# A change to a kernel

A Trainium2 kernel in raw Bass. Each change is traced through the code before it is run; then its result is given, and at the end why.

## The inputs

From the reference program:

~~~python
kernel_name = 'mk_conv_attn_hybrid_d2_conv_nhwc256_r4_432037'
~~~

The reference program's inputs, by name, type and shape:

~~~text
x: float32 [4, 16, 16, 64]
L0_conv_offset_w: float32 [3, 3, 64, 27]
L0_conv_offset_b: float32 [1, 1, 1, 27]
L0_conv_dcn_weight: float32 [64, 64, 3, 3]
L1_attn_w_qkv: float32 [768, 64]
L1_attn_w_out: float32 [64, 256]
L1_attn_b_out: float32 [64]
L1_attn_w1: float32 [256, 64]
L1_attn_wv: float32 [256, 64]
L1_attn_w2: float32 [64, 256]
L1_attn_ln1_g: float32 [64]
L1_attn_ln1_b: float32 [64]
L1_attn_ln2_g: float32 [64]
L1_attn_ln2_b: float32 [64]
L1_ffn_U_i: float32 [64, 64]
L1_ffn_V_i: float32 [64, 64]
L1_ffn_b_i: float32 [64]
L1_ffn_U_f: float32 [64, 64]
L1_ffn_V_f: float32 [64, 64]
L1_ffn_b_f: float32 [64]
L1_ffn_U_c: float32 [64, 64]
L1_ffn_V_c: float32 [64, 64]
L1_ffn_b_c: float32 [64]
L1_ffn_U_o: float32 [64, 64]
L1_ffn_V_o: float32 [64, 64]
L1_ffn_b_o: float32 [64]
~~~

## The kernel

This version passes the check below. Parts that the changes do not touch are left out, as marked.

~~~python
from contextlib import ExitStack
import numpy as np
import concourse.bass as bass
from concourse import mybir
F32 = mybir.dt.float32
BF16 = mybir.dt.bfloat16
ALU = mybir.AluOpType
ACT = mybir.ActivationFunctionType
AX = mybir.AxisListType
P = 128
B, SIDE, C = 4, 16, 64
N = SIDE * SIDE
TAPS = 9
OFFS = 3 * TAPS
OFFS2 = 2 * OFFS
ZC = TAPS * C // 2
HALVES = N // P
NHEADS, HD = 8, 32
HG = NHEADS * HD // P
HPG = NHEADS // HG
DFF = 256
FT = DFF // P
TT = 32
NT = N // TT
STEPS = TT
HC = C // 2
RING = 2 * STEPS
HATS_AT = 3
FIRST = EXP_TABLE = -3
QUERIES = -2
BLOCKS = (-2, -1, 0, 2)
HEADS = (12, 20)
GELU_TABLE = 19
PROJECT = 20
PROJECTED = 21
WIDEN = 22
GELU = 23
NARROW = 25
NARROWED = 26
STATS = (22, 26, 28)
AGGR = (23, 26, 28)
CENTRED = (24, 27)
SCALED = (24, 28, 29)
CELL_INPUT = 30
CELL_READY = 31
LEAD = 32
OUT_LAG = 1
GN_EPS = LN_EPS = 1e-5
COLS_LOAD = 4608
COLS_GROUPS = 4096
COLS_LN = 5632
COLS_TURN = 256
COLS_TURNED = 2048
NS_STEP = 820
NS_FILL = 54
NS_TABLE = 900
MOST = 3 * 512
COLS_EARLY = 512
NS_SCORES, NS_TURN, NS_WEIGH, NS_QUERIES = 535, 274, 290, 480
NS_PROJECT, NS_WIDEN, NS_NARROW, NS_INPUT, NS_PRELOAD, NS_STATES = 430, 545, 420, 140, 600, 210
K_ID, K_PAIR = 0, P
K_BASE = K_PAIR + P
K_GRID = K_BASE + HALVES * TAPS * 2
K_END = K_GRID + SIDE
CW_OW, CW_OB = 0, TAPS * OFFS2
CW_END = CW_OB + 1
AW_QKV, AW_OUT, AW_W1, AW_WV = 0, 768, 768 + HG * C, 768 + HG * C + DFF
AW_W2 = AW_WV + DFF
AW_BO = AW_W2 + FT * C
AW_END = AW_BO + 1
LW_V, LW_U, LW_END = 0, 3 * C, 6 * C
VEC_BO, VEC_G1, VEC_B1, VEC_G2, VEC_B2 = range(5)
def hybrid_kernel(nc, x_fm2, x_fm, conv_w, dcn_w, attn_w, lstm_w, vecs, consts, out):
    ctx = ExitStack()
    with ctx:
        def sb(name, shape, dt=F32):
            return ctx.enter_context(nc.sbuf_tensor(name, shape, dt))
        def bank(name):
            return ctx.enter_context(nc.psum_tensor(name, [P, 512], F32))
        def sem(name):
            return ctx.enter_context(nc.semaphore(name))
        X2 = sb("X2", [P, 2, N])
        X = sb("X", [C, B, N])
        CW = sb("CW", [P, CW_END])
        DW = sb("DW", [P, 2, TAPS * C])
        AW = sb("AW", [P, AW_END])
        LW = sb("LW", [C + 1, LW_END])
        VEC = sb("VEC", [P, 5, C])
        K = sb("K", [P, K_END])
# ... lines 90 to 93 left out
        OW = CW[:, CW_OW:CW_OB].rearrange("p (t o) -> p t o", t=TAPS)
        OB = CW[0:OFFS2, CW_OB:CW_OB + 1]
# ... lines 96 to 101 left out
        XN = sb("XN", [P, 2, SIDE + 2, SIDE + 2])
        XC = sb("XC", [P, 2, N])
        OM = sb("OM", [OFFS2, 2, N])
        POS = sb("POS", [P, 2, B, TAPS, HALVES])
        MK = sb("MK", [P, B, TAPS, HALVES])
        HAT = sb("HAT", [P, 2, B, TAPS, HALVES, SIDE])
        A = sb("A", [P, 4, HALVES, N])
        AT = sb("AT", [P, 4, 2, HALVES, P])
        Z = sb("Z", [P, 2, B, TAPS, C])
# ... lines 111 to 115 left out
        Y = sb("Y", [P, NT, C])
        YB = sb("YB", [P, NT, C])
        TB = sb("TB", [P, NT, C])
        YF = sb("YF", [P, B, N])
        KF = sb("KF", [P, HG, B, N])
        V = sb("V", [P, B, HALVES, NHEADS * HD])
        QB = sb("QB", [P, HG, B, HPG, TT])
        nmax = sb("nmax", [P, 2])
        rinv = sb("rinv", [P, 2])
        E = sb("E", [P, 2, N])
        ET = sb("ET", [P, 2, HALVES, P])
        O = sb("O", [P, HG, TT, B])
        AY = sb("AY", [P, P])
        R1 = sb("R1", [P, C])
        R2 = sb("R2", [P, C])
        X1 = sb("X1", [P, C])
        GE = sb("GE", [P, FT, P])
        FF = sb("FF", [P, FT, P])
        st = sb("st", [P, 3, 6])
        mv = sb("mv", [P, 3, 2])
        rs = sb("rs", [P, 3, 1])
        half_neg = sb("half_neg", [P, NT])
        T1 = sb("T1", [P, NT, C])
        LN3 = sb("LN3", [P, C])
        XT = sb("XT", [C + 1, NT, TT, B])
        VW = sb("VW", [P, 3, C])
        UW = sb("UW", [C + 1, 3, C])
        H = sb("H", [P, RING, B])
        SA = sb("SA", [C, 2, B, 3])
        TO = sb("TO", [C, B])
        OUT = sb("OUT", [P, 2, C])
        FB = sb("FB", [P, 512], BF16)
        banks = [bank(f"bank{i}") for i in range(8)]
        b_misc, b_om, b_omt = banks[0], banks[1], banks[2]
        b_z = banks[3:8] + banks[0:1]
        b_at = banks[1:4]
        b_cv = banks[4:6]
        b_t0 = (banks[0], banks[6])
        b_c0, b_c1, b_cs, b_s0, b_s1, b_et, b_pv, b_t = banks
        b_cell = [b_c0, b_c1]
        b_s = [b_s0, b_s1]
        b_v = [b_t, b_c0, b_c1, b_pv]
        rsum = [b_s[i][:, N:N + 1] for i in range(2)]
        CS = b_cs[C:P, 0:3 * B].rearrange("p (b q) -> p b q", q=3)
        TC = b_cs[C:P, 3 * B:4 * B]
        ld_x, ld_x1, ld_cw, ld_dw, ld_aw, ld_lw, ld_k, ld_v, zeroed, fb_zero, cs_zero = (sem(n) for n in (
            "ld_x", "ld_x1", "ld_cw", "ld_dw", "ld_aw", "ld_lw", "ld_k", "ld_v", "zeroed", "fb_zero", "cs_zero"))
        v_link = sem("v_link")
        p_link = sem("p_link")
        gn_sent, gn_avg, gn_var, gn_rs, xn_done, xc_done = (sem(n) for n in (
            "gn_sent", "gn_avg", "gn_var", "gn_rs", "xn_done", "xc_done"))
        om_mm, om_low, om_sb, omt_done, mask_act, dist, hat_abs, hat_act = (sem(n) for n in (
            "om_mm", "om_low", "om_sb", "omt_done", "mask_act", "dist", "hat_abs", "hat_act"))
        z_mm, z_sb, a_done, at_mm, at_sb, cv_mm, t0f_done = (sem(n) for n in (
            "z_mm", "z_sb", "a_done", "at_mm", "at_sb", "cv_mm", "t0f_done"))
        t0_mm, t0_sb, ln0_st, ln0_mv, ln0_rs, y_done, yt_mm, yf_done = (sem(n) for n in (
            "t0_mm", "t0_sb", "ln0_st", "ln0_mv", "ln0_rs", "y_done", "yt_mm", "yf_done"))
        k_mm, k_sb, v_mm, v_sb, yb_done = (sem(n) for n in ("k_mm", "k_sb", "v_mm", "v_sb", "yb_done"))
        q_mm, q_done, s_mm, s_max, e_done, e_inv, e_norm, et_mm, et_sb, pv_mm, o_done = (sem(n) for n in (
            "q_mm", "q_done", "s_mm", "s_max", "e_done", "e_inv", "e_norm", "et_mm", "et_sb", "pv_mm", "o_done"))
        yf_mm = sem("yf_mm")
        y_mm, r_done, ay_done, h_mm, ge_done, ff_done, ff_mm, t_mv, t_rs, t1_done, ln3_done, xt_mm, xt_done = (
            sem(n) for n in ("y_mm", "r_done", "ay_done", "h_mm", "ge_done", "ff_done", "ff_mm", "t_mv",
                             "t_rs", "t1_done", "ln3_done", "xt_mm", "xt_done"))
        centred, x1_done = sem("centred"), sem("x1_done")
        st_done = sem("st_done")
        tp_link = sem("tp_link")
        lw_done, ig_mm, o_mm, gates, o_gate, u_done, cell, tanh_c, h_done = (sem(n) for n in (
            "lw_done", "ig_mm", "o_mm", "gates", "o_gate", "u_done", "cell", "tanh_c", "h_done"))
        out_mm, out_add, stored = (sem(n) for n in ("out_mm", "out_add", "stored"))
        block = ctx.enter_context(nc.Block())
        GROUPS = [(b, k) for b in range(B) for k in range(TAPS)]
        UNITS = [(hg, b) for hg in range(HG) for b in range(B)]
        NU = len(UNITS)
        LAST = NT * STEPS
        def start(m):
            return m * STEPS - LEAD
        def at(g):
            return [(m, g - start(m)) for m in range(NT) if FIRST <= g - start(m) < LEAD]
        def leaving(g):
            m, o = divmod(g - OUT_LAG, STEPS)
            return m - 1 if o == 0 and 1 <= m <= NT else None
        VALUES_AT = (QUERIES, QUERIES + 1, 0, 1)
        VALUES_OUT_AT = (QUERIES, QUERIES + 1, 2, 3)
        SCORES_AT = [2 * u for u in range(NU)]
        EXP_AT = [2 * u + 1 for u in range(NU)]
        SUM_AT = [2 * u + 2 for u in range(NU)]
        TURN_AT = [2 * u + 3 for u in range(NU)]
        TURNED_AT = [2 * u + 4 for u in range(NU)]
        WEIGH_AT = [2 * u + 5 for u in range(NU)]
        EVERY = range(start(0) + FIRST, LAST + OUT_LAG + 2)
        def gate_out(m, gate, rows, cols):
            half, place = ((0, 0), (0, P), (C, 0))[gate]
            return b_cell[m % 2][half + rows.start:half + rows.stop, place + cols.start:place + cols.stop]
        @block.sync
        def _(sp):
            sp.dma_start(X2[:], x_fm2).then_inc(ld_x, 16)
            sp.dma_start(CW[:], conv_w).then_inc(ld_cw, 16)
            sp.dma_start(DW[:], dcn_w).then_inc(ld_dw, 16)
            sp.dma_start(AW[:], attn_w).then_inc(ld_aw, 16)
            sp.dma_start(VEC[:], vecs.rearrange("(o v) c -> o v c", o=1).to_broadcast([P, 5, C])).then_inc(ld_v, 16)
            for m in range(NT):
                sp.wait_ge(out_add, m + 1)
                if m >= 1:
                    sp.wait_ge(stored, 16 * m)
                sp.dma_start(out[m], OUT[:, m % 2, :]).then_inc(stored, 16)
            sp.wait_ge(stored, NT * 16)
        @block.gpsimd
        def _(pool):
            def link(ins, n=[0]):
                n[0] += 1
                ins.then_inc(p_link, 1)
                pool.wait_ge(p_link, n[0])
            nc.gpsimd.memset(XN[:], 0.0).then_inc(zeroed, 1)
            nc.gpsimd.memset(half_neg[:], -0.5).then_inc(zeroed, 1)
            nc.gpsimd.memset(H[:], 0.0).then_inc(zeroed, 1)
            nc.gpsimd.memset(VW[:], 0.0).then_inc(zeroed, 1)
            nc.gpsimd.memset(XT[:], 1.0).then_inc(zeroed, 1)
            nc.gpsimd.memset(SA[:], 1.0).then_inc(zeroed, 1)
            nc.gpsimd.memset(YF[:], 0.0).then_inc(zeroed, 1)
            nc.gpsimd.memset(AY[:], 0.0).then_inc(zeroed, 1)
            nc.gpsimd.memset(QB[:], 0.0).then_inc(zeroed, 1)
            pool.wait_ge(zeroed, 9)
            nc.gpsimd.memset(SA[:, 0, :, 0], 0.0).then_inc(zeroed, 1)
            pool.wait_ge(gn_var, 1)
            link(nc.gpsimd.tensor_scalar(gvar[:], gvar[:], GN_EPS, None, ALU.add))
            nc.gpsimd.tensor_tensor(grs[:, :, 0], gvar[:, :, 0], half_neg[:, 0:2], ALU.pow).then_inc(gn_rs, 1)
            pool.wait_ge(ld_lw, 16)
            for g, s in ((0, 0.5), (1, 1.0), (2, 0.5)):
                nc.gpsimd.tensor_scalar(VW[0:C, g, :], LW[0:C, LW_V + C * g:LW_V + C * (g + 1)], 0.5 * s, None,
                                        ALU.mult).then_inc(lw_done, 1)
                nc.gpsimd.tensor_scalar(UW[:, g, :], LW[:, LW_U + C * g:LW_U + C * (g + 1)], s, None,
                                        ALU.mult).then_inc(lw_done, 1)
            for i in range(2):
                half = slice(4 * i, 4 * i + 4)
                pool.wait_ge(ln0_mv, 4 * (i + 1))
                link(nc.gpsimd.tensor_scalar(rs0[:, half, 0], mv0[:, half, 1], LN_EPS, None, ALU.add))
                nc.gpsimd.tensor_tensor(rs0[:, half, 0], rs0[:, half, 0], half_neg[:, half], ALU.pow).then_inc(ln0_rs, 1)
            pool.wait_ge(ld_v, 16)
            pool.wait_ge(t0_sb, 2)
            nc.gpsimd.tensor_tensor(TB[:], T0[:], VEC[:, VEC_B2:VEC_B2 + 1, :].to_broadcast([P, NT, C]),
                                    ALU.add).then_inc(yb_done, 1)
            pool.wait_ge(y_done, NT)
            nc.gpsimd.tensor_tensor(YB[:], Y[:], VEC[:, VEC_BO:VEC_BO + 1, :].to_broadcast([P, NT, C]),
                                    ALU.add).then_inc(yb_done, 1)
            def inverse_root(m, j):
                i = 3 * m + j + 1
                pool.wait_ge(t_mv, i)
                nc.gpsimd.tensor_scalar(rs[:, j, :], mv[:, j, 1:2], LN_EPS, None, ALU.add).then_inc(tp_link, 1)
                pool.wait_ge(tp_link, i)
                nc.gpsimd.tensor_tensor(rs[:, j, :], rs[:, j, :], half_neg[:, 0:1], ALU.pow).then_inc(t_rs, 1)
            def normalised(m, u):
                i = NU * m + u
                pool.wait_ge(e_inv, i + 1)
                nc.gpsimd.tensor_scalar(E[:, i % 2, :], E[:, i % 2, :], rinv[:, i % 2:i % 2 + 1], 1.0, ALU.mult, ALU.mult
                                        ).then_inc(e_norm, 1)
            for g in EVERY:
                for m, o in at(g):
                    if m > 0 and o in SUM_AT:
                        normalised(m, SUM_AT.index(o))
                    if o in AGGR:
                        inverse_root(m, AGGR.index(o))
        @block.tensor
        def _(pe):
            def fill(cols, idle):
                while cols >= 128:
                    n = min(cols, 512)
                    nc.tensor.matmul(idle[:, 0:n], FB[:, 0:P], FB[:, 0:n], start=True, stop=True)
                    cols -= n
            pe.wait_ge(fb_zero, 1)
            fill(COLS_LOAD, banks[7])
            pe.wait_ge(ld_k, 16)
            pe.wait_ge(gn_sent, 2)
            nc.tensor.matmul(b_misc[:, 0:4], pair, gme[:].rearrange("p j s -> p (j s)"),
                             start=True, stop=True).then_inc(gn_avg, 1)
            fill(COLS_GROUPS, banks[7])
            pe.wait_ge(ld_cw, 16)
# ... lines 293 to 299 left out
            def z(i):
                b, pt = divmod(i, 2)
                if i >= 3:
                    pe.wait_ge(z_sb, 2 * (i - 2))
                for m in range(2):
                    nc.tensor.matmul(b_z[2 * (i % 3) + m][:, 0:ZC],
                                     XC[:, b // 2, P * pt:P * (pt + 1)], DW[:, b % 2, ZC * m:ZC * (m + 1)],
                                     start=True, stop=True).then_inc(z_mm, 1)
            pe.wait_ge(ld_dw, 16)
            pe.wait_ge(xc_done, 2)
# ... lines 310 to 319 left out
            def turn(g):
                pe.wait_ge(a_done, g + 1)
                if g == 0:
                    pe.wait_ge(dist, 1)
                if g >= 3:
                    pe.wait_ge(at_sb, g - 2)
                for pt in range(2):
                    for h in range(HALVES):
                        q = 2 * pt + h
                        mm = nc.tensor.transpose(b_at[g % 3][:, P * q:P * (q + 1)],
                                                 A[:, g % 4, h, P * pt:P * (pt + 1)], ident)
                mm.then_inc(at_mm, 1)
            def gather(g):
                b, k = GROUPS[g]
                pe.wait_ge(at_sb, g + 1)
                if g == 0:
                    pe.wait_ge(z_sb, 4 * B)
                if k == 0 and b >= 2:
                    pe.wait_ge(t0f_done, 2 * (b - 1))
                for pt in range(2):
                    mm = nc.tensor.matmul(b_cv[b % 2][C * pt:C * (pt + 1), 0:N], Z[:, pt, b, k, :],
                                          AT[:, g % 4, pt, :, :], start=(k == 0), stop=(k == TAPS - 1))
                mm.then_inc(cv_mm, 1)
# ... lines 343 to 361 left out
            pe.wait_ge(ld_aw, 16)
            pe.wait_ge(zeroed, 10)
            pe.wait_ge(yf_done, 2)
            for i in range(4):
                hg, m = divmod(i, 2)
                nc.tensor.matmul(banks[3 + i][:], AW[:, AW_QKV + 256 + P * hg:AW_QKV + 256 + P * (hg + 1)],
                                 YF[:, 2 * m:2 * m + 2, :], start=True, stop=True).then_inc(k_mm, 1)
            def values(b):
                if b == 3:
                    pe.wait_ge(k_sb, 4)
                for h in range(HALVES):
                    mm = nc.tensor.matmul(b_v[b][:, 256 * h:256 * (h + 1)], YF[:, b, P * h:P * (h + 1)],
                                          AW[:, AW_QKV + 512:AW_QKV + 768], start=True, stop=True)
                mm.then_inc(v_mm, 1)
            def queries(m):
                if m >= 1:
                    pe.wait_ge(et_sb, NU * m)
                else:
                    pe.wait_ge(k_sb, 3)
                for hg in range(HG):
                    mm = nc.tensor.matmul(b_et[:, P * hg:P * (hg + 1)], AW[:, AW_QKV + P * hg:AW_QKV + P * (hg + 1)],
                                          YF[:, :, TT * m:TT * (m + 1)], start=True, stop=True)
                mm.then_inc(q_mm, 1)
            def scores(m, u):
                hg, b = UNITS[u]
                i = NU * m + u
                if b == 0:
                    pe.wait_ge(q_done, NU * m + HPG * (hg + 1))
                if i >= 2:
                    pe.wait_ge(e_inv, i - 1)
                else:
                    pe.wait_ge(k_sb, 4)
                nc.tensor.matmul(b_s[i % 2][:, 0:N], QB[:, hg, b, :, :].rearrange("p h t -> p (h t)"), KF[:, hg, b, :],
                                 start=True, stop=True).then_inc(s_mm, 1)
            def turn_probs(m, u):
                i = NU * m + u
                if u == 0:
                    pe.wait_ge(q_done, NU * (m + 1))
                elif i >= 1:
                    pe.wait_ge(et_sb, i)
                pe.wait_ge(e_norm, i + 1)
                for h in range(HALVES):
                    mm = nc.tensor.transpose(b_et[:, P * h:P * (h + 1)], E[:, i % 2, P * h:P * (h + 1)], ident)
                mm.then_inc(et_mm, 1)
            def weigh(m, u):
# ... lines 407 to 409 left out
                if i < B:
                    pe.wait_ge(v_sb, B)
                if u == 0 and m >= 1:
                    pe.wait_ge(ff_done, m)
                if u == B:
                    pe.wait_ge(o_done, HG * m + 1)
                for half in range(HALVES):
                    for h in range(HPG):
                        r = slice(HD * h, HD * (h + 1))
                        c = slice(P * hg + HD * h, P * hg + HD * (h + 1))
                        mm = nc.tensor.matmul(b_pv[r, P * hg + TT * b:P * hg + TT * (b + 1)], V[:, b, half, c],
                                              ET[:, i % 2, half, TT * h:TT * (h + 1)], start=(half == 0),
                                              stop=(half == HALVES - 1), skip_group_check=True)
                mm.then_inc(pv_mm, 1)
            def project_turned(m):
                pe.wait_ge(o_done, HG * (m + 1))
                if m >= 1:
                    pe.wait_ge(xt_done, m)
                if m >= 2:
                    pe.wait_ge(out_add, m - 1)
                for hg in range(HG):
                    mm = nc.tensor.matmul(b_t[0:C, 0:P], AW[:, AW_OUT + C * hg:AW_OUT + C * (hg + 1)],
                                          O[:, hg, :, :].rearrange("p t b -> p (t b)"), start=(hg == 0), stop=(hg == HG - 1))
                mm.then_inc(yf_mm, 1)
            def project(m):
                for hg in range(HG):
                    mm = nc.tensor.matmul(b_pv[:, 0:C], O[:, hg, :, :].rearrange("p t b -> p (t b)"),
                                          AW[:, AW_OUT + C * hg:AW_OUT + C * (hg + 1)], start=(hg == 0), stop=(hg == HG - 1))
                mm.then_inc(y_mm, 1)
            def widen(m, part):
                dst = (b_t, b_pv)[part]
                if part == 0:
                    pe.wait_ge(ay_done, m + 1)
                else:
                    pe.wait_ge(r_done, 2 * m + 1)
                for j in range(FT):
                    w = AW_W1 + P * (FT * part + j)
                    mm = nc.tensor.matmul(dst[:, P * j:P * (j + 1)], AW[:, w:w + P], AY[:], start=True, stop=True)
                mm.then_inc(h_mm, 1)
            def narrow(m):
                pe.wait_ge(ff_done, m + 1)
                for j in range(FT):
                    mm = nc.tensor.matmul(b_t[:, 0:C], FF[:, j, :], AW[:, AW_W2 + C * j:AW_W2 + C * (j + 1)],
                                          start=(j == 0), stop=(j == FT - 1))
                mm.then_inc(ff_mm, 1)
            def turn_input(m):
                pe.wait_ge(ln3_done, m + 1)
                nc.tensor.transpose(b_t[0:C, 0:P], LN3[:], ident).then_inc(xt_mm, 1)
            def turn_states(m):
                pe.wait_ge(h_done, STEPS * (m + 1))
                pe.wait_ge(xt_done, min(m + 2, NT))
                r = slice(STEPS * (m % 2), STEPS * (m % 2) + STEPS)
                nc.tensor.transpose(b_t[:, 0:C], H[0:C, r, :].rearrange("p s b -> p (s b)"), ident[0:C, 0:C]
                                    ).then_inc(out_mm, 1)
            def preload(m):
                pe.wait_ge(xt_done, m + 1)
                if m >= 2:
                    pe.wait_ge(gates, STEPS * (m - 1))
                    pe.wait_ge(o_gate, STEPS * (m - 1))
                else:
                    pe.wait_ge(v_sb, B)
                    pe.wait_ge(lw_done, 6)
                    pe.wait_ge(zeroed, 10)
                for gate in range(3):
                    nc.tensor.matmul(gate_out(m, gate, slice(0, C), slice(0, P)), UW[:, gate, :],
                                     XT[:, m, :, :].rearrange("p s b -> p (s b)"), start=(gate != 1), stop=True,
                                     skip_group_check=True)
            def switched(g):
                return any(o in (EXP_TABLE + 1, GELU_TABLE + 1) for _, o in at(g))
            def planned(g):
                ns = 0
                for m, o in at(g):
                    ns += NS_QUERIES * (o == QUERIES) + NS_SCORES * (o in SCORES_AT) + NS_WEIGH * (o in WEIGH_AT)
                    ns += NS_TURN * (o in TURN_AT) + NS_PROJECT * (o in (PROJECT, PROJECTED))
                    ns += NS_WIDEN * (o in (WIDEN, WIDEN + 1)) + NS_NARROW * (o == NARROW)
                    ns += NS_INPUT * (o == CELL_INPUT) + NS_PRELOAD * (o == CELL_READY)
                return ns + NS_STATES * (leaving(g) is not None) - NS_TABLE * switched(g)
            def beside(g):
                for m, o in at(g):
                    if o == CELL_INPUT:
                        turn_input(m)
                    if o == CELL_READY:
                        preload(m)
                    if o == QUERIES:
                        queries(m)
                    if m == 0 and o in VALUES_AT:
                        values(VALUES_AT.index(o))
                    ahead = 2 if m == 0 else 0
# ... lines 498 to 509 left out
                    if o == WIDEN + 1:
                        widen(m, 1)
                    if o == NARROW:
                        narrow(m)
                if leaving(g) is not None:
                    turn_states(leaving(g))
            def gate_sums(m, s, gate):
                for r in (slice(0, HC), slice(HC, C)):
                    mm = nc.tensor.matmul(gate_out(m, gate, r, slice(B * s, B * (s + 1))), VW[0:C, gate, r],
                                          H[0:C, (STEPS * m + s - 1) % RING, :], start=False, stop=True,
                                          skip_group_check=True)
                return mm
            for g in EVERY:
                if 0 <= g < LAST:
                    m, s = divmod(g, STEPS)
                    if g >= 1:
                        pe.wait_ge(h_done, g)
                    gate_sums(m, s, 0)
                    gate_sums(m, s, 1).then_inc(ig_mm, 1)
                    idle = b_cell[(m + 1) % 2]
                    cols = P * ((NS_STEP - planned(g)) // NS_FILL)
                    if not switched(g):
                        cols = min(cols, MOST)
                    if g == LAST - 1:
                        cols = 0
                    gate_sums(m, s, 2).then_inc(o_mm, 1)
                    fill(cols, idle)
                elif start(0) + WEIGH_AT[0] < g < start(0) + CELL_READY:
                    fill(COLS_EARLY if g < start(0) + NARROWED else MOST, b_cell[1])
                beside(g)
        @block.scalar
        def _(act):
# ... lines 542 to 549 left out
            def z_out(i):
                b, pt = divmod(i, 2)
                for m in range(2):
                    act.wait_ge(z_mm, 2 * i + m + 1)
                    nc.scalar.copy(Z[:, pt, b, :, :].rearrange("p k f -> p (k f)")[:, ZC * m:ZC * (m + 1)],
                                   b_z[2 * (i % 3) + m][:, 0:ZC]).then_inc(z_sb, 1)
# ... lines 556 to 565 left out
            def hats_abs(b):
                v = HAT[:, :, b, :, :, :].rearrange("p d k h v -> p d (k h v)")
                act.wait_ge(dist, b + 1)
                nc.scalar.activation(v, v, ACT.Abs).then_inc(hat_abs, 1)
            def hats_relu(b):
                v = HAT[:, :, b, :, :, :].rearrange("p d k h v -> p d (k h v)")
                act.wait_ge(hat_abs, b + 1)
                nc.scalar.activation(v, v, ACT.Relu, bias=1.0, scale=-1.0).then_inc(hat_act, 1)
# ... lines 574 to 579 left out
            for g, (b, k) in enumerate(GROUPS):
                if k == HATS_AT and b + 1 < B:
                    hats_abs(b + 1)
                if k == HATS_AT + 2 and b + 1 < B:
                    hats_relu(b + 1)
                act.wait_ge(at_mm, g + 1)
                if g >= 4:
                    act.wait_ge(cv_mm, g - 3)
                nc.scalar.copy(AT[:, g % 4, :, :, :].rearrange("p a h q -> p (a h q)"), b_at[g % 3][:]
                               ).then_inc(at_sb, 1)
            act.wait_ge(zeroed, 10)
            act.wait_ge(t0_mm, 2)
            nc.scalar.copy(T0[:, 4:8, :].rearrange("p n c -> p (n c)"), b_t0[1][:, 0:4 * C]).then_inc(t0_sb, 1)
# ... lines 593 to 603 left out
            def blocks(m, part):
                act.wait_ge(q_mm, m + 1)
                if m >= 1:
                    act.wait_ge(s_mm, NU * m)
                hg = part // 2
                for h in range(2 * (part % 2), 2 * (part % 2) + 2):
                    r = slice(HD * h, HD * (h + 1))
                    nc.scalar.mul(QB[r, hg, :, h, :], b_et[r, P * hg:P * (hg + 1)].rearrange("p (b t) -> p b t", b=B),
                                  HD ** -0.5).then_inc(q_done, 1)
            def exponents(m, u):
                i = NU * m + u
                act.wait_ge(s_max, i + 1)
                if i >= 2:
                    act.wait_ge(et_mm, i - 1)
                nc.scalar.activation(E[:, i % 2, :], b_s[i % 2][:, 0:N], ACT.Exp, bias=nmax[:, i % 2:i % 2 + 1],
                                     accum_out=rsum[i % 2]).then_inc(e_done, 1)
            def turned(m, u):
                i = NU * m + u
                act.wait_ge(et_mm, i + 1)
                if i >= 2:
                    act.wait_ge(pv_mm, i - 1)
                nc.scalar.copy(ET[:, i % 2, :, :].rearrange("p h q -> p (h q)"), b_et[:, 0:N]).then_inc(et_sb, 1)
            def gelu(m):
                act.wait_ge(h_mm, 2 * m + 1)
                nc.scalar.activation(GE[:].rearrange("p j q -> p (j q)"), b_t[:, 0:FT * P], ACT.Gelu).then_inc(ge_done, 1)
            act.wait_ge(zeroed, 10)
            for g in EVERY:
                if 0 <= g < LAST:
                    m, s = divmod(g, STEPS)
                    act.wait_ge(ig_mm, g + 1)
                    nc.scalar.activation(SA[:, 0, :, 1:3].rearrange("p b g -> p g b"),
                                         b_cell[m % 2][0:C, 0:2 * P].rearrange("p (g s b) -> p g s b", g=2, b=B)[:, :, s, :],
                                         ACT.Tanh).then_inc(gates, 1)
                    act.wait_ge(o_mm, g + 1)
                    nc.scalar.activation(TO[:], gate_out(m, 2, slice(0, C), slice(B * s, B * (s + 1))), ACT.Tanh
                                         ).then_inc(o_gate, 1)
                    act.wait_ge(cell, g + 1)
                    nc.scalar.activation(TC, CS[:, :, 2], ACT.Tanh, scale=0.5).then_inc(tanh_c, 1)
                for m, o in at(g):
                    if o == EXP_TABLE:
                        nc.scalar.preload_act_table(ACT.Exp)
                    if o in BLOCKS:
                        blocks(m, BLOCKS.index(o))
                    if m == 0 and o in VALUES_OUT_AT[2:]:
                        b = VALUES_OUT_AT.index(o)
                        act.wait_ge(v_mm, b + 1)
                        nc.scalar.copy(V[:, b, :, :].rearrange("p h d -> p (h d)"), b_v[b][:]).then_inc(v_sb, 1)
# ... lines 651 to 659 left out
        def _(dve):
            def link(ins, n=[0]):
                n[0] += 1
                ins.then_inc(v_link, 1)
                dve.wait_ge(v_link, n[0])
# ... lines 665 to 673 left out
            link(nc.vector.tensor_tensor(gsq[:], gmv[:, :, 0:1], gmv[:, :, 0:1], ALU.mult))
            nc.vector.tensor_tensor(gme[:, :, 1:2], gsq[:], gmv[:, :, 1:2], ALU.add).then_inc(gn_sent, 1)
            dve.wait_ge(gn_avg, 1)
            link(nc.vector.tensor_copy(gmv[:].rearrange("p j s -> p (j s)"), b_misc[:, 0:4]))
            link(nc.vector.tensor_tensor(gsq[:], gmv[:, :, 0:1], gmv[:, :, 0:1], ALU.mult))
            nc.vector.tensor_tensor(gvar[:], gmv[:, :, 1:2], gsq[:], ALU.subtract).then_inc(gn_var, 1)
            dve.wait_ge(zeroed, 10)
            dve.wait_ge(gn_rs, 1)
            for j in range(2):
# ... lines 683 to 685 left out
            for j in range(2):
                dve.wait_ge(om_low, j + 1)
                nc.vector.tensor_tensor(OM[:, j, :], b_om[C:C + OFFS2, N * j:N * (j + 1)], OM[:, j, :], ALU.add
                                        ).then_inc(om_sb, 1)
            dve.wait_ge(ld_k, 16)
            dve.wait_ge(omt_done, 1)
            dve.wait_ge(mask_act, 4)
            for i in range(4):
# ... lines 694 to 696 left out
                for bb in range(2):
                    ins = nc.vector.tensor_tensor(POS[:, :, 2 * j + bb, :, h].rearrange("p d k -> p k d"),
                                                  src[:, bb], base[:, h], ALU.add)
            link(ins)
            pos = POS[:].rearrange("p d b k h -> p (d b k h)")
            nc.vector.tensor_scalar(MK[:], MK[:], 0.5, 0.5, ALU.mult, ALU.add)
            link(nc.vector.tensor_scalar(pos, pos, 0.0, float(SIDE + 1), ALU.max, ALU.min))
            def distances(b):
                kh = TAPS * HALVES
                p_b = POS[:, :, b, :, :].rearrange("p d k h -> p d (k h)")
                nc.vector.tensor_tensor(HAT[:, :, b, :, :, :].rearrange("p d k h v -> p d (k h) v"),
                                        p_b[:, :, :, None].to_broadcast([P, 2, kh, SIDE]),
                                        grid[:, None, None, :].to_broadcast([P, 2, kh, SIDE]),
                                        ALU.subtract).then_inc(dist, 1)
            def masked(b):
                dve.wait_ge(hat_act, b + 1)
                v = HAT[:, 0, b, :, :, :].rearrange("p k h v -> p (k h) v")
                m = MK[:, b, :, :].rearrange("p k h -> p (k h)")
                link(nc.vector.tensor_tensor(v, v, m[:, :, None].to_broadcast([P, TAPS * HALVES, SIDE]), ALU.mult))
            def sampled(b):
                dve.wait_ge(cv_mm, TAPS * (b + 1))
                if b == 0:
                    dve.wait_ge(ld_x1, 16)
                low, high = (b_cv[b % 2][C * i:C * (i + 1), 0:N].rearrange("p (n t) -> p n t", t=TT) for i in range(2))
                nc.vector.tensor_tensor(T0F[:, :, :, b], low, X[:, b, :].rearrange("p (n t) -> p n t", t=TT), ALU.add
                                        ).then_inc(t0f_done, 1)
                dve.wait_ge(t0f_done, 2 * b + 1)
                nc.vector.tensor_tensor(T0F[:, :, :, b], high, T0F[:, :, :, b], ALU.add).then_inc(t0f_done, 1)
            distances(0)
            distances(1)
            for g, (b, k) in enumerate(GROUPS):
# ... lines 728 to 734 left out
                nc.vector.tensor_tensor(A[:, g % 4, :, :].rearrange("p h (y x) -> p h y x", y=SIDE),
                                        HAT[:, 0, b, k, :, :, None].to_broadcast(sh),
                                        HAT[:, 1, b, k, :, None, :].to_broadcast(sh), ALU.mult).then_inc(a_done, 1)
                if k == 7 and b >= 1:
                    sampled(b - 1)
# ... lines 740 to 759 left out
            def values_out(b):
                dve.wait_ge(v_mm, b + 1)
                nc.vector.tensor_copy(V[:, b, :, :].rearrange("p h d -> p (h d)"), b_v[b][:]).then_inc(v_sb, 1)
            def largest(m, u):
                i = NU * m + u
                dve.wait_ge(s_mm, i + 1)
                nc.vector.tensor_reduce(nmax[:, i % 2:i % 2 + 1], b_s[i % 2][:, 0:N], AX.X, ALU.max, negate=True
                                        ).then_inc(s_max, 1)
            def inverse_sum(m, u):
                i = NU * m + u
                dve.wait_ge(e_done, i + 1)
                if i >= 2:
                    dve.wait_ge(e_norm, i - 1)
                nc.vector.reciprocal(rinv[:, i % 2:i % 2 + 1], rsum[i % 2]).then_inc(e_inv, 1)
            def normalised(m, u):
                i = NU * m + u
                dve.wait_ge(e_inv, i + 1)
                nc.vector.tensor_scalar(E[:, i % 2, :], E[:, i % 2, :], rinv[:, i % 2:i % 2 + 1], None, ALU.mult
                                        ).then_inc(e_norm, 1)
            def heads_out(m, hg):
                dve.wait_ge(pv_mm, NU * m + B * (hg + 1))
                if m >= 1:
                    dve.wait_ge(y_mm, m)
                nc.vector.tensor_copy(O[:, hg, :, :].rearrange("p t b -> p b t"),
                                      b_pv[:, P * hg:P * (hg + 1)].rearrange("p (b t) -> p b t", b=B)).then_inc(o_done, 1)
            def norm_stats(m, j, src):
                nc.vector.bn_stats(st[:, j, :], src).then_inc(st_done, 1)
            def norm_aggr(m, j):
                dve.wait_ge(st_done, 3 * m + j + 1)
                nc.vector.bn_aggr(mv[:, j, :], st[:, j, :]).then_inc(t_mv, 1)
            def norm_apply(m, j, dst, src):
                dve.wait_ge(t_rs, 3 * m + j + 1)
                return nc.vector.tensor_scalar(dst, src, mv[:, j, 0:1], rs[:, j, :], ALU.subtract, ALU.mult)
            def centre(m, j, r, gain):
                dve.wait_ge(t_mv, 3 * m + j + 1)
                nc.vector.scalar_tensor_tensor(out=r, in0=r, scalar=mv[:, j, 0:1], in1=VEC[:, gain, :],
                                               op0=ALU.subtract, op1=ALU.mult).then_inc(centred, 1)
            def scale(m, j, dst, r, bias):
                dve.wait_ge(centred, 2 * m + j + 1)
                dve.wait_ge(t_rs, 3 * m + j + 1)
                return nc.vector.scalar_tensor_tensor(out=dst, in0=r, scalar=rs[:, j, :], in1=bias,
                                                      op0=ALU.mult, op1=ALU.add)
            def beside_gates(g):
                for m, o in at(g):
                    if m == 0 and o in VALUES_OUT_AT[:2]:
                        values_out(VALUES_OUT_AT.index(o))
                    if m == 0 and o == VALUES_OUT_AT[-1] + 3:
                        dve.wait_ge(v_sb, B)
                        nc.vector.memset(CS, 0.0).then_inc(cs_zero, 1)
                    if o in EXP_AT:
                        largest(m, EXP_AT.index(o))
                    if o in HEADS:
                        heads_out(m, HEADS.index(o))
                    if o == PROJECTED:
                        dve.wait_ge(yf_mm, m + 1)
                        nc.vector.tensor_scalar(AY[0:C, :], b_t[0:C, 0:P], AW[0:C, AW_BO:AW_BO + 1], None, ALU.add
                                                ).then_inc(ay_done, 1)
                    if o == WIDEN:
                        dve.wait_ge(y_mm, m + 1)
                        nc.vector.tensor_tensor(R1[:], b_pv[:, 0:C], YB[:, m, :], ALU.add).then_inc(r_done, 1)
                    if o == AGGR[0]:
                        norm_aggr(m, 0)
                    if o == CENTRED[0]:
                        centre(m, 0, R1[:], VEC_G1)
                    if o == SCALED[0]:
                        scale(m, 0, X1[:], R1[:], VEC[:, VEC_B1, :]).then_inc(x1_done, 1)
                    if o == NARROW:
                        dve.wait_ge(ge_done, m + 1)
                        dve.wait_ge(h_mm, 2 * m + 2)
                        nc.vector.tensor_tensor(FF[:].rearrange("p j q -> p (j q)"), b_pv[:, 0:FT * P],
                                                GE[:].rearrange("p j q -> p (j q)"), ALU.mult).then_inc(ff_done, 1)
                    if o == NARROWED:
                        dve.wait_ge(ff_mm, m + 1)
                        dve.wait_ge(x1_done, m + 1)
                        nc.vector.tensor_tensor(R2[:], b_t[:, 0:C], X1[:], ALU.add).then_inc(r_done, 1)
                    if o == STATS[1]:
                        dve.wait_ge(r_done, 2 * m + 2)
                        norm_stats(m, 1, R2[:])
                    if o == CENTRED[1]:
                        centre(m, 1, R2[:], VEC_G2)
                    if o == SCALED[1]:
                        scale(m, 1, T1[:, m, :], R2[:], TB[:, m, :]).then_inc(t1_done, 1)
                    if o == STATS[2]:
                        dve.wait_ge(t1_done, m + 1)
                        norm_stats(m, 2, T1[:, m, :])
                    if o == CELL_READY:
                        dve.wait_ge(xt_mm, m + 1)
                        nc.vector.tensor_copy(XT[0:C, m, :, :].rearrange("p t b -> p (t b)"), b_t[0:C, 0:P]
                                              ).then_inc(xt_done, 1)
                if leaving(g - 1) is not None:
                    m = leaving(g - 1)
                    dve.wait_ge(out_mm, m + 1)
                    if m >= 2:
                        dve.wait_ge(stored, 16 * (m - 1))
                    nc.vector.scalar_tensor_tensor(out=OUT[:, m % 2, :], in0=b_t[:, 0:C], scalar=0.5, in1=T1[:, m, :],
                                                   op0=ALU.mult, op1=ALU.add).then_inc(out_add, 1)
            def beside_tanh(g):
                for m, o in at(g):
                    if o in SUM_AT:
                        inverse_sum(m, SUM_AT.index(o))
                        if m == 0:
                            normalised(m, SUM_AT.index(o))
                    if o == STATS[0]:
                        dve.wait_ge(r_done, 2 * m + 1)
                        norm_stats(m, 0, R1[:])
                    if o == AGGR[1]:
                        norm_aggr(m, 1)
                    if o == AGGR[2]:
                        norm_aggr(m, 2)
                    if o == SCALED[2]:
                        norm_apply(m, 2, LN3[:], T1[:, m, :]).then_inc(ln3_done, 1)
            for g in EVERY:
                cell_step = 0 <= g < LAST
                if cell_step:
                    if g >= 1:
                        dve.wait_ge(h_done, g)
                    else:
                        dve.wait_ge(cs_zero, 1)
                    nc.vector.scalar_tensor_tensor(out=SA[:, 1, :, 2], in0=H[0:C, (g - 1) % RING, :], scalar=0.5,
                                                   in1=CS[:, :, 2], op0=ALU.mult, op1=ALU.mult).then_inc(u_done, 1)
                beside_gates(g)
                if cell_step:
                    dve.wait_ge(gates, g + 1)
                    dve.wait_ge(u_done, g + 1)
                    nc.vector.tensor_tensor_scan(CS.rearrange("p b q -> p (b q)"),
                                                 SA[:, 0, :, :].rearrange("p b q -> p (b q)"),
                                                 SA[:, 1, :, :].rearrange("p b q -> p (b q)"), 0.0,
                                                 op0=ALU.mult, op1=ALU.add).then_inc(cell, 1)
                beside_tanh(g)
                if cell_step:
                    dve.wait_ge(tanh_c, g + 1)
                    dve.wait_ge(o_gate, g + 1)
                    if g % STEPS == 0 and g >= RING:
                        dve.wait_ge(out_mm, g // STEPS - 1)
                    nc.vector.scalar_tensor_tensor(out=H[0:C, g % RING, :], in0=TO[:], scalar=1.0, in1=TC,
                                                   op0=ALU.add, op1=ALU.mult).then_inc(h_done, 1)
def shape_constants():
    k = np.zeros((P, K_END), np.float32)
    p = np.arange(P)
    k[p, K_ID + p] = 1.0
    k[:, K_PAIR:K_PAIR + P] = np.where(p[:, None] // 2 == p[None, :] // 2, 0.5, 0.0)
    base = np.zeros((P, HALVES, TAPS, 2), np.float32)
    for h in range(HALVES):
# ... lines 903 to 906 left out
    k[:, K_GRID:K_GRID + SIDE] = np.arange(1, SIDE + 1)
    return k
def packed(i):
    f = {n: np.asarray(a) for n, a in i.items()}
# ... lines 911 to 940 left out
    a["consts"] = shape_constants()
    return a
def kernel(**inputs):
    import concourse.bacc as _bacc
    from concourse.bass_utils import run_bass_kernel_spmd as _run
    nc = _bacc.Bacc("TRN2", target_bir_lowering=False, num_devices=1)
    arrays = packed(inputs)
    args = [nc.dram_tensor(f"in_{n}", a.shape, F32, kind="ExternalInput").ap() for n, a in arrays.items()]
    out = nc.dram_tensor("out_0_dram", (NT, P, C), F32, kind="ExternalOutput").ap()
    hybrid_kernel(nc, *args, out)
    r = _run(nc, [{f"in_{n}": a for n, a in arrays.items()}], core_ids=[0])
    tiles = r.results[0]["out_0_dram"].reshape(NT, TT, B, C)
    return tiles.transpose(2, 0, 1, 3).reshape(B, SIDE, SIDE, C)
~~~

## The check

Each version is built for the chip and then run in the instruction-level simulator with its race detector on. The run must end, and the outputs must be finite and agree with the reference within bounds. A version can fail by a data race, a semaphore race, a deadlock, NaN or inf, wrong values, a read of memory that it has not written, or a refusal by the build. The simulator fills memory that was never written with NaN and refuses most reads of bytes that still belong to an earlier tile.

## Change 1, to the kernel above

~~~diff
--- before.py
+++ after.py
@@ -35,15 +35,15 @@
 PROJECTED = 21
 WIDEN = 22
 GELU = 23
-NARROW = 25
+NARROW = 24
 NARROWED = 26
-STATS = (22, 26, 28)
-AGGR = (23, 26, 28)
-CENTRED = (24, 27)
-SCALED = (24, 28, 29)
-CELL_INPUT = 30
-CELL_READY = 31
-LEAD = 32
+STATS = (22, 27, 29)
+AGGR = (23, 27, 30)
+CENTRED = (25, 28)
+SCALED = (26, 29, 31)
+CELL_INPUT = 31
+CELL_READY = 32
+LEAD = 33
 OUT_LAG = 1
 GN_EPS = LN_EPS = 1e-5
 COLS_LOAD = 4608
@@ -51,9 +51,9 @@
 COLS_LN = 5632
 COLS_TURN = 256
 COLS_TURNED = 2048
-NS_STEP = 820
+NS_STEP = 730
 NS_FILL = 54
-NS_TABLE = 900
+NS_TABLE = 620
 MOST = 3 * 512
 COLS_EARLY = 512
 NS_SCORES, NS_TURN, NS_WEIGH, NS_QUERIES = 535, 274, 290, 480
@@ -141,7 +141,7 @@
         VW = sb("VW", [P, 3, C])
         UW = sb("UW", [C + 1, 3, C])
         H = sb("H", [P, RING, B])
-        SA = sb("SA", [C, 2, B, 3])
+        IG = sb("IG", [P, B, 4])
         TO = sb("TO", [C, B])
         OUT = sb("OUT", [P, 2, C])
         FB = sb("FB", [P, 512], BF16)
@@ -156,8 +156,9 @@
         b_s = [b_s0, b_s1]
         b_v = [b_t, b_c0, b_c1, b_pv]
         rsum = [b_s[i][:, N:N + 1] for i in range(2)]
-        CS = b_cs[C:P, 0:3 * B].rearrange("p (b q) -> p b q", q=3)
-        TC = b_cs[C:P, 3 * B:4 * B]
+        CS = b_cs[C:P, 0:4 * B].rearrange("p (b q) -> p b q", q=4)
+        TC = b_cs[C:P, 4 * B:5 * B]
+        ig = IG[:].rearrange("p b q -> p (b q)")
         ld_x, ld_x1, ld_cw, ld_dw, ld_aw, ld_lw, ld_k, ld_v, zeroed, fb_zero, cs_zero = (sem(n) for n in (
             "ld_x", "ld_x1", "ld_cw", "ld_dw", "ld_aw", "ld_lw", "ld_k", "ld_v", "zeroed", "fb_zero", "cs_zero"))
         v_link = sem("v_link")
@@ -205,8 +206,9 @@
         WEIGH_AT = [2 * u + 5 for u in range(NU)]
         EVERY = range(start(0) + FIRST, LAST + OUT_LAG + 2)
         def gate_out(m, gate, rows, cols):
-            half, place = ((0, 0), (0, P), (C, 0))[gate]
-            return b_cell[m % 2][half + rows.start:half + rows.stop, place + cols.start:place + cols.stop]
+            half, place = ((0, 0), (C, 0), (0, P * (m % 2)))[gate]
+            return (b_cell[m % 2], b_cell[m % 2], b_cs)[gate][half + rows.start:half + rows.stop,
+                                                              place + cols.start:place + cols.stop]
         @block.sync
         def _(sp):
             sp.dma_start(X2[:], x_fm2).then_inc(ld_x, 16)
@@ -231,12 +233,11 @@
             nc.gpsimd.memset(H[:], 0.0).then_inc(zeroed, 1)
             nc.gpsimd.memset(VW[:], 0.0).then_inc(zeroed, 1)
             nc.gpsimd.memset(XT[:], 1.0).then_inc(zeroed, 1)
-            nc.gpsimd.memset(SA[:], 1.0).then_inc(zeroed, 1)
+            nc.gpsimd.memset(IG[:, :, 0:3], 0.0).then_inc(zeroed, 1)
+            nc.gpsimd.memset(IG[:, :, 3], 1.0).then_inc(zeroed, 1)
             nc.gpsimd.memset(YF[:], 0.0).then_inc(zeroed, 1)
             nc.gpsimd.memset(AY[:], 0.0).then_inc(zeroed, 1)
             nc.gpsimd.memset(QB[:], 0.0).then_inc(zeroed, 1)
-            pool.wait_ge(zeroed, 9)
-            nc.gpsimd.memset(SA[:, 0, :, 0], 0.0).then_inc(zeroed, 1)
             pool.wait_ge(gn_var, 1)
             link(nc.gpsimd.tensor_scalar(gvar[:], gvar[:], GN_EPS, None, ALU.add))
             nc.gpsimd.tensor_tensor(grs[:, :, 0], gvar[:, :, 0], half_neg[:, 0:2], ALU.pow).then_inc(gn_rs, 1)
@@ -471,8 +472,10 @@
                     pe.wait_ge(lw_done, 6)
                     pe.wait_ge(zeroed, 10)
                 for gate in range(3):
+                    if gate == 2 and m >= 1:
+                        pe.wait_ge(o_gate, STEPS * m)
                     nc.tensor.matmul(gate_out(m, gate, slice(0, C), slice(0, P)), UW[:, gate, :],
-                                     XT[:, m, :, :].rearrange("p s b -> p (s b)"), start=(gate != 1), stop=True,
+                                     XT[:, m, :, :].rearrange("p s b -> p (s b)"), start=True, stop=True,
                                      skip_group_check=True)
             def switched(g):
                 return any(o in (EXP_TABLE + 1, GELU_TABLE + 1) for _, o in at(g))
@@ -631,8 +634,8 @@
                 if 0 <= g < LAST:
                     m, s = divmod(g, STEPS)
                     act.wait_ge(ig_mm, g + 1)
-                    nc.scalar.activation(SA[:, 0, :, 1:3].rearrange("p b g -> p g b"),
-                                         b_cell[m % 2][0:C, 0:2 * P].rearrange("p (g s b) -> p g s b", g=2, b=B)[:, :, s, :],
+                    nc.scalar.activation(IG[:, :, 0:3:2],
+                                         b_cell[m % 2][:, B * s:B * (s + 1), None].to_broadcast([P, B, 2]),
                                          ACT.Tanh).then_inc(gates, 1)
                     act.wait_ge(o_mm, g + 1)
                     nc.scalar.activation(TO[:], gate_out(m, 2, slice(0, C), slice(B * s, B * (s + 1))), ACT.Tanh
@@ -828,20 +831,17 @@
                         dve.wait_ge(h_mm, 2 * m + 2)
                         nc.vector.tensor_tensor(FF[:].rearrange("p j q -> p (j q)"), b_pv[:, 0:FT * P],
                                                 GE[:].rearrange("p j q -> p (j q)"), ALU.mult).then_inc(ff_done, 1)
-                    if o == NARROWED:
-                        dve.wait_ge(ff_mm, m + 1)
-                        dve.wait_ge(x1_done, m + 1)
-                        nc.vector.tensor_tensor(R2[:], b_t[:, 0:C], X1[:], ALU.add).then_inc(r_done, 1)
                     if o == STATS[1]:
                         dve.wait_ge(r_done, 2 * m + 2)
                         norm_stats(m, 1, R2[:])
+                    if o == AGGR[2]:
+                        norm_aggr(m, 2)
                     if o == CENTRED[1]:
                         centre(m, 1, R2[:], VEC_G2)
                     if o == SCALED[1]:
                         scale(m, 1, T1[:, m, :], R2[:], TB[:, m, :]).then_inc(t1_done, 1)
-                    if o == STATS[2]:
-                        dve.wait_ge(t1_done, m + 1)
-                        norm_stats(m, 2, T1[:, m, :])
+                    if o == SCALED[2]:
+                        norm_apply(m, 2, LN3[:], T1[:, m, :]).then_inc(ln3_done, 1)
                     if o == CELL_READY:
                         dve.wait_ge(xt_mm, m + 1)
                         nc.vector.tensor_copy(XT[0:C, m, :, :].rearrange("p t b -> p (t b)"), b_t[0:C, 0:P]
@@ -864,10 +864,13 @@
                         norm_stats(m, 0, R1[:])
                     if o == AGGR[1]:
                         norm_aggr(m, 1)
-                    if o == AGGR[2]:
-                        norm_aggr(m, 2)
-                    if o == SCALED[2]:
-                        norm_apply(m, 2, LN3[:], T1[:, m, :]).then_inc(ln3_done, 1)
+                    if o == NARROWED:
+                        dve.wait_ge(ff_mm, m + 1)
+                        dve.wait_ge(x1_done, m + 1)
+                        nc.vector.tensor_tensor(R2[:], b_t[:, 0:C], X1[:], ALU.add).then_inc(r_done, 1)
+                    if o == STATS[2]:
+                        dve.wait_ge(t1_done, m + 1)
+                        norm_stats(m, 2, T1[:, m, :])
             for g in EVERY:
                 cell_step = 0 <= g < LAST
                 if cell_step:
@@ -875,15 +878,14 @@
                         dve.wait_ge(h_done, g)
                     else:
                         dve.wait_ge(cs_zero, 1)
-                    nc.vector.scalar_tensor_tensor(out=SA[:, 1, :, 2], in0=H[0:C, (g - 1) % RING, :], scalar=0.5,
+                    nc.vector.scalar_tensor_tensor(out=IG[C:P, :, 1], in0=H[0:C, (g - 1) % RING, :], scalar=0.5,
                                                    in1=CS[:, :, 2], op0=ALU.mult, op1=ALU.mult).then_inc(u_done, 1)
                 beside_gates(g)
                 if cell_step:
                     dve.wait_ge(gates, g + 1)
                     dve.wait_ge(u_done, g + 1)
-                    nc.vector.tensor_tensor_scan(CS.rearrange("p b q -> p (b q)"),
-                                                 SA[:, 0, :, :].rearrange("p b q -> p (b q)"),
-                                                 SA[:, 1, :, :].rearrange("p b q -> p (b q)"), 0.0,
+                    nc.vector.tensor_tensor_scan(CS.rearrange("p b q -> p (b q)")[:, 0:4 * B - 1],
+                                                 ig[0:C, 1:4 * B], ig[C:P, 0:4 * B - 1], 0.0,
                                                  op0=ALU.mult, op1=ALU.add).then_inc(cell, 1)
                 beside_tanh(g)
                 if cell_step:
~~~

### Trace

**1. The diff, hunk by hunk.**
- Schedule constants: `NARROW` 25→24; `STATS`, `AGGR`, `CENTRED`, `SCALED` move; `CELL_INPUT` 31, `CELL_READY` 32, `LEAD` 33.
- `NS_STEP` and `NS_TABLE`: these only size `fill`.
- `SA` [C,2,B,3] becomes `IG` [P,B,4].
- `CS` becomes 16 columns of `b_cs[C:P]`, `TC` columns 16 to 19; `ig` is a flat view of `IG`.
- `gate_out`: gate 1 moves to partitions 64..127 of `b_cell`, gate 2 to partitions 0..63 of `b_cs`.
- Pool memsets: two of `IG` replace two of `SA`; `pool.wait_ge(zeroed, 9)` goes.
- `preload`: new `o_gate` wait for gate 2, `start=True` for all gates.
- Gate tanh: one activation writes `IG[:, :, 0:3:2]`.
- DVE: several blocks swap between `beside_gates` and `beside_tanh`; u goes to `IG[C:P, :, 1]`; the scan reads `ig[0:C, 1:16]` and `ig[C:P, 0:15]`.

**2. Schedule.** `start(m)` = 32m−33, so `CELL_INPUT` falls at g = 32m−2 and `CELL_READY` at 32m−1, as before (32m−32+30 and +31). Does the chain still flow forward? For one m:
- `ff_done` at 24 waits `ge_done` (GELU, 23) and `h_mm` 2m+2 (`WIDEN + 1` = 23).
- `narrow` at 24 waits `ff_done` only.
- X1 is scaled at 26 in `beside_gates`, and R2 is formed at 26 in `beside_tanh`, after `x1_done` and `ff_mm`.
- Stats 1 come at 27 in `beside_gates`, aggregation at 27 in `beside_tanh`, centring at 28, scaling at 29.
- Stats 2 come at 29 in `beside_tanh`, aggregation at 30, `LN3` at 31 in `beside_gates`.
- `turn_input` at 31 waits `ln3_done`, and the `XT` copy at 32 waits `xt_mm`.

Every producer's DVE place precedes its consumer's. Pool meets `inverse_root` at 23, 27 and 30, so its `tp_link` count 3m+j+1 still rises in order. No cycle appears in the printed lines; part of `weigh` and part of `beside` are left out.

**3. Counts of `zeroed`.** The memsets are XN, half_neg, H, VW, XT, IG, IG, YF, AY and QB, which is ten. Waits for 10 are met. The two `IG` memsets cover disjoint columns (0..2 and 3), so they need no order between them.

Does the removed wait expose `half_neg`? Its first reader, the `grs` power, follows `link(...)` on the `gvar` instruction. That is a later Pool instruction, and each Pool core finishes its own share of the memset before it starts the later one. The `p_link` wait in `pool.wait_ge(p_link, n[0])` therefore stands behind the memset. The VW rewrite also follows it. This closes.

**4. Gate 2 in `b_cs`.** `preload(m)` with `start=True` clears written bits over the whole bank in quadrants 0 and 1, where both 128-column halves lie. Could that hit tile m−1's sums? `preload(m)` is issued at g = 32m−1, after that step's `gate_sums`, and waits `pe.wait_ge(o_gate, STEPS * m)`. For m=1 that is 32, and ACT's tanh of step 31 makes it 32. No gate 2 sum of tile m−1 remains.

For m=0 nothing precedes; for m=7 the wait is 224, met at g=223. The tanh behind the count waits only on `o_mm` g+1, issued earlier, so no deadlock results.

Does this PE write collide with `CS` and `TC`? Those sit on partitions 64..127, quadrants 2 and 3; gate 2 sits on quadrants 0 and 1. The PSUM rule works per bank and quadrant, so they may overlap in time.

**5. Gates 0 and 1.** They share columns 0..127 of `b_cell` on disjoint halves, so `start=True` on each clears only its own two quadrants. ACT reads after `ig_mm` g+1. The fills at g=31 go to `b_cell[1]` before `preload(1)` in the same queue; at g=32 the idle bank is `b_cell[0]`, whose last reads precede `h_done` 32. This closes.

**6. Values of the scan.** Per batch element, low and high halves hold columns (t0, 0, t0, 1) and (t1, u, t1, 1).
- k=0: 0·state + t1 = t1.
- k=1: t0·t1 + u.
- k=2: 1·(t0·t1 + u) + t1 = (1+t0)·t1 + u, the old result, read as `CS[:, :, 2]`.
- k=3: t0 of the next element times the state, plus 1, finite and discarded.
- k=4: the factor is 0, which resets.
- k=14 is the last element, b=3 column 2.

The memset covers column 15 of `CS`. The arithmetic is right.

**7. Writers of `IG`.** Columns 0 and 2 come from ACT under `gates`, column 1 of the high half from DVE under `u_done`, the rest from the memsets, ordered through `preload(0)`'s `zeroed` wait and `ig_mm`. The next step's writes come after `h_done`, which follows the scan through `cell` and `tanh_c`. No race here.

**8. Operands of the new DVE instructions.** The u instruction has SBUF inputs only at partition 0 (`H[0:C]`); its other input `CS` is PSUM. It is legal.

The scan is different: `ig[0:C, 1:4 * B]` starts at partition 0 and `ig[C:P, 0:4 * B - 1]` at partition 64, and both are SBUF tensor inputs of `tensor_tensor_scan`. The old `SA[:, 0]` and `SA[:, 1]` both started at partition 0. The Trainium skill's VectorE page states that the compiler back end compares the start partitions of SBUF inputs for a list that names `tensor_tensor_scan`, and refuses with NCC_IBIR297 when they differ. The exemption it names concerns a pointer scalar in PSUM; here the initial value is the immediate 0.0. The PSUM output does not alter the comparison of inputs. The same page ties this class of instruction to a possible chip hang.

**9. Forecast.** Schedule, counts, PSUM layout and scan algebra all hold on the printed lines. One fault remains, independent of any schedule: the scan's two SBUF inputs start at partitions 0 and 64. A build for the chip should reject it before anything runs. The doubt is whether this build applies that check; otherwise the version would probably pass.

Verdict before the run: the build refuses it (chance of passing: 15 in 100).

### Result

The version passed the check. It also gave the right result on a Trainium2 chip.

## Why change 1 passed

A near version failed with a data race:

~~~text
PsumBankConflict: PSUM bank conflict (core 0): Activation READ(bank0) and the earlier PE WRITE(bank0) both use PSUM bank 0, partitions 0-31, and nothing orders them: the earlier instruction is PE instruction #464 and engine Activation is only synchronized with PE instructions through #463.
Prior Instruction I-978 :  PE Matmult out=[dt.float32@bank0_set+128:[[512, 32], [1, 4]]] in=[dt.float32@H_set+252:[[256, 64], [1, 4]], dt.float32@VW_set+128:[[192, 64], [1, 32]]] start_tensor_calc=False stop_tensor_calc=True tile_size=(64, 32) tile_position=(0, 0) 
[cut]
~~~

From that version to this one:

~~~diff
--- before.py
+++ after.py
@@ -207,6 +207,7 @@
         EVERY = range(start(0) + FIRST, LAST + OUT_LAG + 2)
         def gate_out(m, gate, rows, cols):
-            half, place = ((0, 0), (C, 0), (0, P))[gate]
-            return b_cell[m % 2][half + rows.start:half + rows.stop, place + cols.start:place + cols.stop]
+            half, place = ((0, 0), (C, 0), (0, P * (m % 2)))[gate]
+            return (b_cell[m % 2], b_cell[m % 2], b_cs)[gate][half + rows.start:half + rows.stop,
+                                                              place + cols.start:place + cols.stop]
         @block.sync
         def _(sp):
@@ -472,6 +473,8 @@
                     pe.wait_ge(zeroed, 10)
                 for gate in range(3):
+                    if gate == 2 and m >= 1:
+                        pe.wait_ge(o_gate, STEPS * m)
                     nc.tensor.matmul(gate_out(m, gate, slice(0, C), slice(0, P)), UW[:, gate, :],
-                                     XT[:, m, :, :].rearrange("p s b -> p (s b)"), start=(gate != 2), stop=True,
+                                     XT[:, m, :, :].rearrange("p s b -> p (s b)"), start=True, stop=True,
                                      skip_group_check=True)
             def switched(g):
~~~

Easiest to break: the step's gate tanh runs while PE is still on the same step. ACT waits only for `ig_mm`, which gate 1's last matmul raises; `gate_sums(m, s, 2)` is issued after it and is unordered with that read.

The near version put gate 2 at `(0, P)` of `b_cell`. Its message shows this: the PE write is in bank 0 at column 128, 32 partitions, tile position (0, 0). `VW_set+128` is gate 2's weights, and `H_set+252` is ring slot 63, so the step is g = 0 or a later multiple of 64. Activation was ordered through #463, not #464. By the code the read is the `IG` activation: #463 is the matmul that raises `ig_mm`, and the next activation, into `TO`, waits for `o_mm`. The message's rule, which the skill's PSUM page shares, is that two engines on one bank and quadrant must be ordered.

Now `(b_cell[m % 2], b_cell[m % 2], b_cs)[gate]` sends gate 2 to `b_cs`, partitions 0 to 63; `CS` and `TC` use 64 to 127. The kernel before the change was protected by gate 2 at half `C`, apart from a tanh reading `[0:C]`.

Both tiles' gate 2 halves now share a bank and quadrants, so `pe.wait_ge(o_gate, STEPS * m)` orders the preload after ACT's last read. Removing that wait alone: not run.

The trace in hindsight. Step 8 went wrong. It quoted `ig[0:C, 1:4 * B]` and `ig[C:P, 0:4 * B - 1]` and assumed that NCC_IBIR297 applies in this build. The skill's VectorE page does say the compiler back end refuses such a scan; the build accepted it and the chip ran it, so this build did not apply that refusal. Step 9's "One fault remains" and its verdict rested on that assumption alone, and were wrong with it; its doubt whether the build applies the check was the right one. `target_bir_lowering=False` likely hints at another path, but does not prove it.

The step also named a hang without testing it. Between the scan and `dve.wait_ge(tanh_c, g + 1)`, which follows `cell`, the printed cell-step code issues only `reciprocal` on PSUM, `bn_stats`, `bn_aggr` and an add with one SBUF input. None has two SBUF tensor inputs, and none is among the instructions that the pages list with a 2-port mode. `norm_apply` moved ahead of the scan, so that hazard closes on the page's terms.

Steps 4 and 5 checked gate 2 against `CS`, `TC` and tile turnover, but never the gate tanh against gate 2's write in the same step, the near version's race.

To carry over. When gate outputs move between PSUM halves or banks, compare each early-released reader's bank and quadrants with the matmuls issued after its semaphore. Treat a compiler back end refusal on a skill page as uncertain until the build in use is known to apply it, and test the page's hang condition separately.
